# A change to a kernel

A Trainium2 kernel in raw Bass. Each change is traced through the code before it is run; then its result is given, and at the end why.

## The inputs

From the reference program:

~~~python
kernel_name = 'mk_decoder_postln_d2_seqx_r8_21abf2'
~~~

The reference program's inputs, by name, type and shape:

~~~text
x: float32 [2, 512, 128]
ctx_768: float32 [2, 77, 96]
mask_1x1xSxS2_bk0: bool [1, 1, 512, 77]
L0_attn_ln_g: float32 [128]
L0_attn_ln_b: float32 [128]
L0_attn_Wq: float32 [128, 128]
L0_attn_bq: float32 [128]
L0_attn_Wk: float32 [128, 128]
L0_attn_bk: float32 [128]
L0_attn_Wv: float32 [128, 128]
L0_attn_bv: float32 [128]
L0_attn_Wo: float32 [128, 128]
L0_attn_bo: float32 [128]
L0_xattn_ln_gamma: float32 [128]
L0_xattn_ln_beta: float32 [128]
L0_xattn_Wq: float32 [128, 1024]
L0_xattn_Wkv: float32 [96, 2048]
L0_xattn_Wo: float32 [1024, 128]
L0_xattn_bo: float32 [128]
L0_ffn_shared_w1: float32 [512, 128]
L0_ffn_shared_b1: float32 [512]
L0_ffn_shared_w2: float32 [128, 512]
L0_ffn_shared_b2: float32 [128]
L0_ffn_router_w: float32 [8, 128]
L0_ffn_router_b: float32 [8]
L0_ffn_spec_w1: float32 [8, 512, 128]
L0_ffn_spec_b1: float32 [8, 512]
L0_ffn_spec_w2: float32 [8, 128, 512]
L0_ffn_spec_b2: float32 [8, 128]
L1_attn_ln_w: float32 [128]
L1_attn_ln_b: float32 [128]
L1_attn_Wq: float32 [128, 128]
L1_attn_Wk: float32 [128, 128]
L1_attn_Wv: float32 [128, 256]
L1_attn_Wb: float32 [128, 4]
L1_attn_o_norm_w: float32 [64]
L1_attn_Wo: float32 [256, 128]
L1_xattn_Wq: float32 [128, 128]
L1_xattn_bq: float32 [128]
L1_xattn_Wk: float32 [96, 128]
L1_xattn_bk: float32 [128]
L1_xattn_Wv: float32 [96, 128]
L1_xattn_bv: float32 [128]
L1_xattn_Wo: float32 [128, 128]
L1_xattn_bo: float32 [128]
L1_xattn_ln_gamma: float32 [128]
L1_xattn_ln_beta: float32 [128]
L1_ffn_gate_w: float32 [8, 128]
L1_ffn_expert_gate: float32 [8, 352, 128]
L1_ffn_expert_up: float32 [8, 352, 128]
L1_ffn_expert_down: float32 [8, 128, 352]
L1_ffn_shared_gate: float32 [352, 128]
L1_ffn_shared_up: float32 [352, 128]
L1_ffn_shared_down: float32 [128, 352]
~~~

## The kernel

This version passes the check below. Parts that the changes do not touch are left out, as marked.

~~~python
import numpy as np
import concourse.bass as bass
from concourse import mybir
from contextlib import ExitStack
FP = mybir.dt.float32
U32 = mybir.dt.uint32
I32 = mybir.dt.int32
U8 = mybir.dt.uint8
F16 = mybir.dt.float16
ALU = mybir.AluOpType
ACT = mybir.ActivationFunctionType
AX = mybir.AxisListType
P = 128
B, S, D = 2, 512, 128
HT = S // P
NT = B * HT
CTX, CD = 77, 96
XH, XD = 16, 64
XI = XH * XD
E = 8
NE = E + 1
F0 = 512
C0 = F0 // P
F1 = 352
F1C = [(0, 128), (128, 128), (256, 96)]
GH, GK, GV = 4, 32, 64
CH = 32
NC = S // CH
NM = HT * GH
EH = 16
EP = EH * CTX
EK = (EP + P - 1) // P
ARENA = 17600
XS, WS, HS = 2.0 ** 10, 2.0 ** 6, 2.0 ** 4
PASSES = ((0, 0), (0, 1), (1, 0))
WG = 3
MAGIC = float(0x5F3759DF)
COLS = ["a_g", "a_b", "a_bq", "a_bk", "a_bv", "x_g", "x_b", "d_g", "d_b", "e_bq", "d_on"]
ROWS = [("a_bo", 128), ("x_bo", 128), ("f_b2", 128), ("e_bq", 128), ("e_bk", 128), ("e_bv", 128),
        ("e_bo", 128), ("e_g", 128), ("e_b", 128), ("f_rb", 8)]
ROFF = {}
# ... lines 42 to 45 left out
RTOT = _o
TABS = [("ident", 128), ("head8", 128), ("low_incl", 32),
        ("blk_neg", 128), ("head4", GH), ("ehead", EH), ("iota", 8), ("vmask", EK * 144)]
TOFF = {}
# ... lines 50 to 53 left out
TTOT = _o
def program(nc, a):
    ctx = ExitStack()
    with ctx:
        def sb(name, shape, dt=FP):
            return ctx.enter_context(nc.sbuf_tensor(name, shape, dt))
        def sem(name):
            return ctx.enter_context(nc.semaphore(name))
        ps = ctx.enter_context(nc.psum_tensor("ps", [P, 8, 512], FP))
# ... lines 63 to 74 left out
        w2f = sb("w2f", [P, NE * F0])
# ... lines 76 to 82 left out
        we = sb("we", [P, 2, 128])
        wekv = sb("wekv", [CD, 256])
        def tab(n):
            return tabs[:, TOFF[n][0]:TOFF[n][0] + TOFF[n][1]]
        def row(n):
            return rows[:, ROFF[n][0]:ROFF[n][0] + ROFF[n][1]]
        def col(n):
            return cols[:, COLS.index(n):COLS.index(n) + 1]
        ident = tab("ident")
        z = sb("z", [P, NT, D])
        xT = sb("xT", [P, B * S])
        res = sb("res", [P, NT, D])
# ... lines 95 to 98 left out
        arena = sb("arena", [P, ARENA])
# ... lines 100 to 105 left out
        class Carve:
            def __init__(self):
                self.at = 0
            def __call__(self, *dims):
                n = int(np.prod(dims))
                v = arena[:, self.at:self.at + n]
                self.at += n
                assert self.at <= ARENA, self.at
                names = " ".join(f"d{i}" for i in range(len(dims)))
                if len(dims) > 1:
                    v = v.rearrange(f"p ({names}) -> p {names}", **{f"d{i}": d for i, d in enumerate(dims) if i})
                return v
        cut = Carve()
# ... lines 119 to 121 left out
        cut = Carve()
        b_q = cut(8, 512)
        b_s = cut(3, XH * CTX)
        assert cut.at >= 3 * B * S + 3 * S + 3 * B * S
        b_kT = cut(8, B, 2, CTX)
        b_v = cut(B, XI)
# ... lines 128 to 130 left out
        cut = Carve()
# ... lines 132 to 145 left out
        mbd = w1f[:, 0:2 * NM * 128].rearrange("p (m j) -> p m j", j=128)
        ybd = w2f[:, 0:2 * NM * 128].rearrange("p (m j) -> p m j", j=128)
        d_T = wx[:, 0:3072].rearrange("p (b w n) -> p b w n", b=2, w=3)
        d_wT = wx[:, 3072:4096].rearrange("p (b n) -> p b n", b=2)
        e_kv = z[0:CTX, :, :].rearrange("p t d -> p (t d)")[:, 0:B * 272].rearrange(
            "p (b n) -> p b n", b=B)
        e_k1 = xT[:, 0:B * CTX].rearrange("p (b k) -> p b k", b=B)
        flat = hid[:, :, :, :].rearrange("p a c n -> p (a c n)")
        e_sq = flat[0:CTX, 0:B * 128].rearrange("p (b n) -> p b n", b=B)
        e_kT = flat[:, 0:B * EP].rearrange("p (b n) -> p b n", b=B)
        e_p = w1f[:, 0:2 * EP].rearrange("p (a n) -> p a n", a=2)
        e_q = w1f[:, B * EP:B * EP + 1024].rearrange("p (b n) -> p b n", b=B)
        e_o = w1f[:, B * EP + 1024:B * EP + 1280].rearrange("p (b n) -> p b n", b=2)
        e_oT = w1f[:, B * EP + 1280:B * EP + 1536].rearrange("p (b n) -> p b n", b=2)
        e_vb = w2f[:, 0:B * EK * 144].rearrange("p (b k n) -> p b k n", b=B, k=EK)
        e_pT = w2f[:, B * EK * 144:B * EK * 144 + EK * 128].rearrange("p (k n) -> p k n", k=EK)
        VG = [(b, k, min(k + 3, EK)) for b in range(B) for k in range(0, EK, 3)]
        FD = NE * 2 * F1
        FW = FD + NE * 3 * D
        f_gu = arena[:, 0:FD].bitcast(F16).rearrange("p (s e f) -> p s e f", s=2, e=NE)
        f_dn = arena[:, FD:FW].bitcast(F16).rearrange("p (s e f) -> p s e f", s=2, e=NE)
        xs, hp = [], []
        for at0 in (0, FW):
            n = at0 + B * S
            xs.append(arena[:, at0:n].bitcast(F16).rearrange("p (b s n) -> p b s n", b=B, s=2))
            hp.append(arena[:, n:n + 4096 if not at0 else n + 3072].bitcast(F16).rearrange(
                "p (a s c n) -> p a s c n", a=2, s=2, n=512))
        SPLITS = []
        for name, dst, w in (("w1", w1, F0), ("w2", w2, F0), ("f_gu", f_gu, 2 * F1), ("f_dn", f_dn, 3 * D)):
            for k in range(0, NE, WG):
                n = len(SPLITS)
                if name in ("w1", "w2"):
                    stage = hid[:, n % 2, :, :].rearrange("p c n -> p (c n)")[:, 0:WG * w]
                else:
                    o = FW + (n - 6) % 3 * WG * 2 * F1
                    stage = arena[:, o:o + WG * w]
                SPLITS.append((a[name][:, k:k + WG, :], stage.rearrange("p (e f) -> p e f", e=WG),
                               dst[:, :, k:k + WG, :]))
        sems = {}
        def s(name):
            if name not in sems:
                sems[name] = sem(name)
            return sems[name]
        LOADS = [("x", res[:, :, :], a["x"].rearrange("(t p) d -> p t d", p=P)),
# ... lines 190 to 202 left out
                 ("wdo", wdo[:, :, :], a["wdo"]),
                 ("we", we[:, :, :], a["we"]),
                 ("wekv", wekv[:, :], a["wekv"]),
                 ("spread", spread[:, :], a["spread"])]
        def need(eng, *names):
            for n in names:
                eng.wait_ge(s("in_" + n), 16)
        A, X, F, G, EX, H = range(6)
        def turn_bank(use, half):
            return 4 * half + 3 if use == EX else 6 + half
        def nth(use, half):
            return 2 * use + half + 1
        def tok(half):
            return slice(half * S, half * S + S)
        def til(half):
            return slice(half * HT, half * HT + HT)
        NI = NT + 3
        RING = []
# ... lines 221 to 227 left out
        RAT = {e: n for n, e in enumerate(RING)}
        def ring(n):
            return 3 + n % 3
        def ringed(kind, i, r):
            return 1 + sum(e[0] != "y" for e in RING[:RAT[(kind, i, r)]])
        def ring_free(eng, n):
            if n >= 3:
                kind, i, r = RING[n - 3]
                if kind == "y":
                    eng.wait_ge(s("b_yadd"), i + 1)
                else:
                    eng.wait_ge(s("b_ringed"), ringed(kind, i, r))
        def r_l(half):
            return sm[:, 64 + 32 * half:96 + 32 * half].rearrange("p (t e) -> p t e", e=E)
        def r_e(half):
            return sm[:, 160 + 32 * half:192 + 32 * half].rearrange("p (t e) -> p t e", e=E)
        block = ctx.enter_context(nc.Block())
        @block.sync
        def _(sp):
            for name, dst, src in LOADS:
                sp.dma_start(dst, src).then_inc(s("in_" + name), 16)
            for n, (src, stage, _) in enumerate(SPLITS):
                if n in (2, 3, 4, 5, 9, 10, 11):
                    sp.wait_ge(s("w_split"), n - 1 if n < 6 else n - 2)
                if n == 6:
                    sp.wait_ge(s("z_ready"), nth(EX, 1))
                sp.dma_start(stage, src).then_inc(s("in_split%d" % n), 16)
            for half in range(2):
                sp.wait_ge(s("out_ready"), half + 1)
                sp.dma_start(a["out"].rearrange("(t p) d -> p t d", p=P)[:, til(half), :],
                             res[:, til(half), :]).then_inc(s("stored"), 16)
            sp.wait_ge(s("stored"), 32)
        @block.gpsimd
        def _(pool):
# ... lines 262 to 264 left out
            def split(n):
                _, stage, dst = SPLITS[n]
                pool.wait_ge(s("in_split%d" % n), 16)
                scale = wscale[:, 0:1].unsqueeze(1).to_broadcast(list(stage.shape))
                nc.gpsimd.tensor_tensor(dst[:, 0], stage, scale, ALU.mult)
                nc.gpsimd.tensor_tensor(stage, stage, scale, ALU.mult).then_inc(s("w_high"), 1)
                pool.wait_ge(s("w_high"), n + 1)
                nc.gpsimd.tensor_tensor(dst[:, 1], stage, dst[:, 0], ALU.subtract).then_inc(s("w_split"), 1)
# ... lines 273 to 321 left out
            for n, (b, k0, k1) in enumerate(VG):
                pool.wait_ge(s("e_spread"), n + 1)
                nc.gpsimd.tensor_tensor(e_vb[:, b, k0:k1, :], e_vb[:, b, k0:k1, :], vm[:, k0:k1, :],
                                        ALU.mult).then_inc(s("e_vb"), 1)
            for n in range(6, 12):
                split(n)
# ... lines 328 to 334 left out
        def _(act):
            def turn(use, half, g=None, b=None):
                act.wait_ge(s("turned"), nth(use, half))
                kw = dict(scale=col(g), bias=col(b)) if g else {}
                nc.scalar.activation(xT[:, tok(half)], ps[:, turn_bank(use, half), :], ACT.Identity, **kw).then_inc(
                    s("xT_ready"), 1)
# ... lines 341 to 369 left out
            for i in range(NI):
# ... lines 371 to 377 left out
                if 2 <= i < NT + 2:
                    for r in range(4):
                        n = RAT[("pT", i - 2, r)]
                        act.wait_ge(s("b_ring"), n + 1)
                        nc.scalar.activation(
                            b_pT[0:CTX, 4 * r:4 * r + 4, :],
                            ps[0:CTX, ring(n), :].rearrange("p (j n) -> p j n", j=4),
                            ACT.Copy).then_inc(s("b_ringed"), 1)
                if 3 <= i:
                    for r in range(2):
                        n = RAT[("oT", i - 3, r)]
                        act.wait_ge(s("b_ring"), n + 1)
                        nc.scalar.activation(b_oT[:, 4 * r:4 * r + 4, :],
                                             ps[:, ring(n), :].rearrange("p (j n) -> p j n", j=4),
                                             ACT.Copy).then_inc(s("b_ringed"), 1)
                if i < NT:
                    act.wait_ge(s("b_sub"), i + 1)
                    nc.scalar.activation(b_s[:, i % 3, :], b_s[:, i % 3, :], ACT.Exp).then_inc(
                        s("b_exp"), 1)
            def split_x(which, half):
                use = (F, H)[which]
                turn(use, half)
                act.wait_ge(s("xT_ready"), nth(use, half))
                if which:
                    act.wait_ge(s("w_split"), 12)
                nc.scalar.activation(xs[which][:, half, 0, :], xT[:, tok(half)], ACT.Copy, scale=XS).then_inc(
                    s("x_high"), 1)
            def r_exp(which, half):
                act.wait_ge(s("r_shift"), 2 * which + half + 1)
                nc.scalar.activation(r_e(half), r_e(half), ACT.Exp).then_inc(s("r_exp"), 1)
# ... lines 408 to 449 left out
            for half in range(2):
                for w in range(3):
                    act.wait_ge(s("d_turn_ps"), 3 * half + w + 1)
                    nc.scalar.activation(d_T[:, half, w, :], ps[:, 4 * half + w, :], ACT.Copy).then_inc(
                        s("d_turn"), 1)
            act.wait_ge(s("d_ab"), 1)
            nc.scalar.activation(d_P.rearrange("p (b t) i -> p b t i", b=8),
                                 ps[:, :, 0:256].rearrange("p b (t w i) -> p b t w i", t=HT, w=2)[:, :, :, 1, :],
                                 ACT.Copy).then_inc(s("d_pt"), 1)
            act.wait_ge(s("e_kT_ps"), 1)
            nc.scalar.activation(e_k1, ps[:, 0, 0:B * CTX].rearrange("p (b k) -> p b k", b=B),
                                 ACT.Copy).then_inc(s("e_k1"), 1)
            for half in range(2):
                act.wait_ge(s("d_uw_ps"), half + 1)
                uw = ps[:, 4 * half:4 * half + 4, 0:384].rearrange("p t (h w) -> p t h w", h=GH)
                for t in range(HT):
                    nc.scalar.activation(d_u[:, half, t, :, :], uw[:, t, :, 0:GV], ACT.Copy)
                    ins = nc.scalar.activation(d_w[:, half, t, :].rearrange("p (h k) -> p h k", h=GH),
                                               uw[:, t, :, GV:96], ACT.Copy)
                ins.then_inc(s("d_uw"), 1)
            for half in range(2):
                act.wait_ge(s("d_wT_ps"), half + 1)
                nc.scalar.activation(d_wT[:, half, :], ps[:, 4 * half, :], ACT.Copy).then_inc(s("d_wT"), 1)
            for t in range(HT):
                act.wait_ge(s("d_o_ps"), t + 1)
                o = ps[:, 6 + t % 2, :].rearrange("p (b n) -> p b n", b=2)
                nc.scalar.activation(d_o[:, :, t, :, :].rearrange("p b h w -> p b (h w)"), o, ACT.Copy)
                nc.scalar.activation(d_sq[:, :, t, :, :].rearrange("p b h w -> p b (h w)"), o,
                                     ACT.Square).then_inc(s("d_sq"), 1)
            for n, (b, k0, k1) in enumerate(VG):
                act.wait_ge(s("e_vb_ps"), n + 1)
                nc.scalar.activation(e_vb[:, b, k0:k1, :],
                                     ps[:, 4 + n % 2, 0:144 * (k1 - k0)].rearrange("p (k n) -> p k n", n=144),
                                     ACT.Copy).then_inc(s("e_spread"), 1)
            for half in range(2):
                for w in range(2):
                    act.wait_ge(s("d_oT_ps"), 2 * half + w + 1)
                    nc.scalar.activation(d_T[:, half, w, :], ps[:, 4 * half + w, :], ACT.Copy).then_inc(
                        s("d_oT"), 1)
            act.wait_ge(s("e_kT"), 2)
            for half in range(2):
                turn(EX, half)
                act.wait_ge(s("e_q_ps"), half + 1)
                nc.scalar.activation(e_q[:, half, :], ps[:, 2 * half, :], ACT.Identity,
                                     bias=col("e_bq")).then_inc(s("e_q"), 1)
            for i in range(NT + 2):
                if i < NT:
                    act.wait_ge(s("e_sc"), i + 1)
                    act.wait_ge(s("e_scale"), i // HT + 1)
                    nc.scalar.activation(e_p[:, i % 2, :].rearrange("p (i k) -> p i k", i=4),
                                         ps[:, 0:4, 0:4 * CTX], ACT.Exp,
                                         scale=sm[:, 256 + i:257 + i]).then_inc(s("e_exp"), 1)
                if 1 <= i <= NT:
                    for r in range(3):
                        n = 3 * (i - 1) + r
                        m = 4 if r < 2 else 2
                        act.wait_ge(s("e_pT_ps"), n + 1)
                        if r < 2:
                            ins = nc.scalar.activation(e_pT[:, 4 * r:4 * r + 4, :],
                                                       ps[:, 4 + n % 2, :].rearrange("p (k n) -> p k n", k=4),
                                                       ACT.Copy)
                        else:
                            nc.scalar.activation(e_pT[:, 8, :], ps[:, 4 + n % 2, 0:128], ACT.Copy)
                            ins = nc.scalar.activation(e_pT[0:EP - 9 * 128, 9, :],
                                                       ps[0:EP - 9 * 128, 4 + n % 2, 128:256], ACT.Copy)
                        ins.then_inc(s("e_pT"), 1)
                if 2 <= i:
                    t = i - 2
                    act.wait_ge(s("e_oT_ps"), t + 1)
                    nc.scalar.activation(e_oT[:, t % 2, :], ps[:, 6 + t % 2, 256:384], ACT.Copy).then_inc(
                        s("e_oT"), 1)
            split_x(1, 0)
            r_exp(1, 0)
            def f_high(n):
                g, c = divmod(n, 3)
                w = F1C[c][1]
                act.wait_ge(s("f_h"), n + 1)
                if g >= 2:
                    act.wait_ge(s("f_y"), g - 1)
                nc.scalar.activation(hp[1][0:w, g % 2, 0, c, :], hid[0:w, g % 2, c, :], ACT.Copy).then_inc(
                    s("f_high"), 1)
            for n in range(6 * NE):
                g, c = divmod(n, 3)
                w = F1C[c][1]
                if g >= 2:
                    act.wait_ge(s("f_low"), n - 5)
# ... lines 536 to 545 left out
        def _(dve):
            done = [0]
            def link(ins):
                done[0] += 1
                ins.then_inc(s("dve_chain"), 1)
                dve.wait_ge(s("dve_chain"), done[0])
            def bc(ap, shape):
                return ap.to_broadcast(shape)
            def inv_sqrt(v, y, w):
                link(nc.vector.tensor_scalar(w.bitcast(U32), v.bitcast(U32), 1, None,
                                             ALU.logical_shift_right))
                link(nc.vector.tensor_scalar(y.bitcast(I32), w.bitcast(I32), -1.0, MAGIC, ALU.mult, ALU.add))
                for _ in range(3):
                    link(nc.vector.tensor_tensor(w, y, y, ALU.mult))
                    link(nc.vector.scalar_tensor_tensor(w, w, -0.5, v, ALU.mult, ALU.mult))
                    link(nc.vector.scalar_tensor_tensor(y, w, 1.5, y, ALU.add, ALU.mult))
            def norm(src, dst, half):
                for t in range(HT * half, HT * half + HT):
                    ins = nc.vector.bn_stats(bn6[:, t, :], src[:, t, :])
                link(ins)
                for t in range(HT * half, HT * half + HT):
                    ins = nc.vector.bn_aggr(bn2[:, t, :], bn6[:, t, :])
                link(ins)
                v, w, y = rt[:, 0, 0:HT], rt[:, 1, 0:HT], rt[:, 2, 0:HT]
                link(nc.vector.tensor_scalar(v, bn2[:, til(half), 1], 1e-5, None, ALU.add))
                inv_sqrt(v, y, w)
                for t in range(HT):
                    ins = nc.vector.tensor_scalar(dst[:, HT * half + t, :], src[:, HT * half + t, :],
                                                  bn2[:, HT * half + t, 0:1], y[:, t:t + 1],
                                                  ALU.subtract, ALU.mult)
                return ins
            def rowb(n, k):
                return row(n).unsqueeze(1).to_broadcast([P, k, ROFF[n][1]])
            def shift(which, half, extra):
                L, Ex = r_l(half), r_e(half)
                dve.wait_ge(s("r_logit"), 2 * which + half + 1)
                lp = ps[:, 6 + half, 0:HT * E].rearrange("p (t e) -> p t e", e=E)
                if extra is None:
                    link(nc.vector.tensor_copy(L, lp))
                else:
                    link(nc.vector.tensor_tensor(L, lp, rowb(extra, HT), ALU.add))
                m = sm[:, 300:304]
                link(nc.vector.tensor_reduce(m, L, AX.X, ALU.max))
                nc.vector.tensor_tensor(Ex, L, m.unsqueeze(2).to_broadcast([P, HT, E]),
                                        ALU.subtract).then_inc(s("r_shift"), 1)
# ... lines 591 to 623 left out
            for half in range(2):
                norm(res, z, half).then_inc(s("z_ready"), 1)
            need(dve, "rows")
            for half in range(2):
# ... lines 628 to 645 left out
            def join(half, bank, name, n):
                dve.wait_ge(s(name), n)
                link(nc.vector.tensor_tensor(pre[:, til(half), :],
                                             ps[:, bank, :].rearrange("p (t d) -> p t d", t=HT),
                                             pre[:, til(half), :], ALU.add))
            for half in range(2):
                join(half, 3 * half + 1, "a_y", half + 1)
            for half in range(2):
                link(norm(pre, res, half))
                norm(res, z, half).then_inc(s("z_ready"), 1)
                link(nc.vector.tensor_tensor(pre[:, til(half), :], res[:, til(half), :], rowb("x_bo", HT),
                                             ALU.add))
            def low_x(which, half):
                dve.wait_ge(s("x_high"), 2 * which + half + 1)
                nc.vector.scalar_tensor_tensor(xs[which][:, half, 1, :], xT[:, tok(half)], XS,
                                               xs[which][:, half, 0, :], ALU.mult, ALU.subtract).then_inc(
                    s("x_low"), 1)
            def to_experts(half):
                norm(pre, res, half).then_inc(s("z_ready"), 1)
                dve.wait_ge(s("z_ready"), nth(F, half))
                link(nc.vector.tensor_tensor(pre[:, til(half), :], res[:, til(half), :],
                                             rowb("f_b2", HT), ALU.add))
# ... lines 668 to 711 left out
            def gather(which, half, e, bank):
                for t in range(HT * half, HT * half + HT):
                    y = ps[:, bank, 128 * (t % HT):128 * (t % HT) + 128]
                    if e == 0:
                        ins = nc.vector.scalar_tensor_tensor(pre[:, t, :], y, 1.0 / (WS * HS), pre[:, t, :],
                                                             ALU.mult, ALU.add)
                    else:
                        ins = nc.vector.scalar_tensor_tensor(pre[:, t, :], y, comb[:, t, e - 1:e],
                                                             pre[:, t, :], ALU.mult, ALU.add)
                return ins
            def c_low(g):
                for c in range(C0):
                    dve.wait_ge(s("c_high"), C0 * g + c + 1)
                    nc.vector.scalar_tensor_tensor(hp[0][:, g % 2, 1, c, :], hid[:, g % 2, c, :], HS,
                                                   hp[0][:, g % 2, 0, c, :], ALU.mult,
                                                   ALU.subtract).then_inc(s("c_low"), 1)
            route(0, 0, 0.0)
            def twice(half):
                nc.vector.tensor_tensor(pre[:, til(half), :], res[:, til(half), :], res[:, til(half), :],
                                        ALU.add)
            c_low(0)
            for half in range(2):
                for e in range(NE):
# ... lines 735 to 751 left out
                    if g == NE + 2:
                        norm(res, z, 0).then_inc(s("z_ready"), 1)
                    if g == NE + 3:
                        twice(0)
            link(norm(pre, res, 1))
            norm(res, z, 1).then_inc(s("z_ready"), 1)
            twice(1)
            for half in range(2):
# ... lines 760 to 808 left out
            def at(buf, off, *dims):
                row_len = int(np.prod(buf.shape[1:]))
                return bass.AP(tensor=buf[:, :].tensor, offset=off,
                               ap=[[row_len, P]] + [list(d) for d in dims])
# ... lines 813 to 830 left out
                        def piece(v, n):
                            buf, o, si, sk, sj, sg = v
                            if g > ni:
                                return at(buf, o + si * n, (sg, g), (sk, nk), (sj, nj))
                            return at(buf, o + sg * n, (si, ni), (sk, nk), (sj, nj))
# ... lines 836 to 856 left out
            def d_square_sums(t):
                dve.wait_ge(s("d_sq"), t + 1)
                return nc.vector.tensor_reduce(vv.rearrange("p (b t h) -> p b t h", b=2, t=HT)[:, :, t, :],
                                               d_sq[:, :, t, :, :], AX.X, ALU.add)
            def d_less_ws(t):
                dve.wait_ge(s("d_ws"), t + 1)
                u = d_u[:, :, t, :, :].rearrange("p b h w -> p b (h w)")
                nc.vector.tensor_tensor(u, u, ps[:, 4 + t % 2, :].rearrange("p (b n) -> p b n", b=2),
                                        ALU.subtract).then_inc(s("d_u"), 1)
# ... lines 866 to 885 left out
            for half in range(2):
                join(half, 4 * half + 2, "d_y", half + 1)
                norm(pre, res, half).then_inc(s("z_ready"), 1)
            for half in range(2):
                dve.wait_ge(s("e_qt_ps"), half + 1)
# ... lines 891 to 894 left out
            for half in range(2):
# ... lines 896 to 901 left out
                nc.vector.tensor_scalar(sm[:, 256 + HT * half:260 + HT * half], yy, 8.0 ** -0.5, None,
                                        ALU.mult).then_inc(s("e_scale"), 1)
                link(nc.vector.tensor_tensor(pre[:, til(half), :], qp, rowb("e_bo", HT), ALU.add))
            def e_tail(half, step):
                hs = til(half)
                if step == 0:
                    link(norm(pre, z, half))
                elif step == 1:
                    link(nc.vector.tensor_tensor(z[:, hs, :], z[:, hs, :], rowb("e_g", HT), ALU.mult))
                    link(nc.vector.tensor_tensor(z[:, hs, :], z[:, hs, :], rowb("e_b", HT), ALU.add))
                    link(nc.vector.tensor_tensor(pre[:, hs, :], z[:, hs, :], res[:, hs, :], ALU.add))
                else:
                    norm(pre, res, half).then_inc(s("z_ready"), 1)
                    dve.wait_ge(s("z_ready"), nth(H, half))
                    link(nc.vector.tensor_copy(pre[:, hs, :], res[:, hs, :]))
            for i in range(NT + 2):
                if 1 <= i <= NT:
                    t = i - 1
                    dve.wait_ge(s("e_pv"), t + 1)
                    den = rt[:, t % 2, 16:32]
                    link(nc.vector.reciprocal(den, ps[:, 6 + t % 2, 128:144]))
                    nc.vector.tensor_tensor(e_o[:, t % 2, :].rearrange("p (h d) -> p h d", h=EH),
                                            ps[:, 6 + t % 2, 0:128].rearrange("p (h d) -> p h d", h=EH),
                                            den.unsqueeze(2).to_broadcast([P, EH, 8]),
                                            ALU.mult).then_inc(s("e_o"), 1)
                if 2 <= i:
                    t = i - 2
                    dve.wait_ge(s("e_y"), t + 1)
                    nc.vector.tensor_tensor(pre[:, t, :], ps[:, 6 + t % 2, 384:512], pre[:, t, :],
                                            ALU.add).then_inc(s("e_yadd"), 1)
                    dve.wait_ge(s("e_yadd"), t + 1)
                    if HT <= i - 1 < HT + 3:
                        e_tail(0, i - 1 - HT)
            low_x(1, 0)
            shift(1, 0, None)
            def f_acc(g):
                dve.wait_ge(s("f_y"), g + 1)
                gather(1, g // NE, g % NE, 4 + g % 2).then_inc(s("f_acc"), 1)
                dve.wait_ge(s("f_acc"), g + 1)
                if g == NE or g == 2 * NE - 1:
                    norm(pre, res, g // NE if g > NE else 0).then_inc(s("out_ready"), 1)
            for g in range(2 * NE):
                for c in range(3):
                    n = 3 * g + c
                    w = F1C[c][1]
                    dve.wait_ge(s("f_silu"), n + 1)
                    dve.wait_ge(s("f_up_ps"), n + 1)
                    nc.vector.scalar_tensor_tensor(hid[0:w, g % 2, c, :], ps[0:w, 2 * (n % 2) + 1, :],
# ... lines 950 to 955 left out
                if 1 <= g <= 3:
                    e_tail(1, g - 1)
                if g == 5:
                    low_x(1, 1)
# ... lines 960 to 962 left out
            f_acc(2 * NE - 1)
        @block.tensor
        def _(pe):
            mm = nc.tensor.matmul
            def turn(use, half, src):
                pe.wait_ge(s("z_ready"), nth(use, half))
                for t in range(HT):
                    ins = nc.tensor.transpose(ps[:, turn_bank(use, half), 128 * t:128 * t + 128],
                                              src[:, HT * half + t, :], ident)
                ins.then_inc(s("turned"), 1)
            need(pe, "tabs")
            for half in range(2):
                turn(A, half, z)
            need(pe, "wa")
            for half in range(2):
                pe.wait_ge(s("xT_ready"), nth(A, half))
                for j in range(3):
                    mm(ps[:, 3 * half + j, :], wa[:, j, :], xT[:, tok(half)], start=True, stop=True).then_inc(
                        s("a_qkv_ps"), 1)
            for half in range(2):
                pe.wait_ge(s("a_prod"), half + 1)
                mm(ps[:, 3 * half, :], tab("head8"), a_prod[:, tok(half)], start=True, stop=True).then_inc(
                    s("a_gap"), 1)
            need(pe, "ctxT", "wxkv")
# ... lines 987 to 1009 left out
            def b_queries(half):
                if half == 0:
                    pe.wait_ge(s("xT_ready"), nth(X, 0))
                for r in range(8):
                    n = RAT[("q", half, r)]
                    ring_free(pe, n)
                    mm(ps[:, ring(n), :], wxq[:, 128 * r:128 * r + 128], xT[:, tok(half)],
                       start=True, stop=True).then_inc(s("b_ring"), 1)
            def b_scores(t):
                if t % HT == 0:
                    pe.wait_ge(s("b_ringed"), ringed("q", t // HT, 7))
                if t >= 1:
                    pe.wait_ge(s("b_max"), t)
                for r in range(8):
                    ins = mm(ps[:, r // 3, 2 * CTX * (r % 3):2 * CTX * (r % 3 + 1)],
                             b_q[:, r, 128 * (t % HT):128 * (t % HT) + 128],
                             b_kT[:, r, t // HT, :, :].rearrange("p a k -> p (a k)"), start=True, stop=True)
                ins.then_inc(s("b_sc"), 1)
            def b_turn_p(t):
                pe.wait_ge(s("b_exp"), t + 1)
                for r in range(4):
                    n = RAT[("pT", t, r)]
                    ring_free(pe, n)
                    for j in range(4):
                        h = 4 * r + j
                        ins = nc.tensor.transpose(ps[0:CTX, ring(n), 128 * j:128 * j + 128],
                                                  b_s[:, t % 3, CTX * h:CTX * h + CTX], ident)
                    ins.then_inc(s("b_ring"), 1)
            def b_values(t):
                pe.wait_ge(s("b_ringed"), ringed("pT", t, 3))
                if t >= 1:
                    pe.wait_ge(s("b_o"), t)
                else:
                    pe.wait_ge(s("xT_ready"), nth(X, 1))
                for h in range(XH):
                    ins = mm(ps[:, 6 + h // 8, XD * (h % 8):XD * (h % 8) + XD], b_pT[0:CTX, h, :],
                             b_v[0:CTX, t // HT, XD * h:XD * h + XD], start=True, stop=True)
                ins.then_inc(s("b_pv"), 1)
            def b_turn_o(t):
                pe.wait_ge(s("b_o"), t + 1)
                for r in range(2):
                    n = RAT[("oT", t, r)]
                    ring_free(pe, n)
                    for j in range(4):
                        k = 128 * (4 * r + j)
                        ins = nc.tensor.transpose(ps[:, ring(n), 128 * j:128 * j + 128],
                                                  b_o[:, t % 2, k:k + 128], ident)
                    ins.then_inc(s("b_ring"), 1)
            def b_project(t):
                n = RAT[("y", t, 0)]
                if t == 0:
                    need(pe, "wxo")
                ring_free(pe, n)
                pe.wait_ge(s("b_ringed"), ringed("oT", t, 1))
                for k in range(8):
                    ins = mm(ps[:, ring(n), 0:128], b_oT[:, k, :], wxo[:, k, :], start=(k == 0), stop=(k == 7))
                ins.then_inc(s("b_ring"), 1)
# ... lines 1067 to 1083 left out
            def logits(which, half):
                pe.wait_ge(s("xT_ready"), nth(H if which else F, half))
                for t in range(HT):
                    ins = mm(ps[:, 6 + half, E * t:E * t + E],
                             xT[:, S * half + 128 * t:S * half + 128 * t + 128], router[:, which, :],
                             start=True, stop=True)
                ins.then_inc(s("r_logit"), 1)
            need(pe, "router", "fb2")
            logits(0, 0)
            def c_hidden(g):
                half, e = divmod(g, NE)
                if e == 0:
                    pe.wait_ge(s("x_low"), half + 1)
                    pe.wait_ge(s("w_split"), 6)
                for c in range(C0):
                    if g >= 1:
                        pe.wait_ge(s("c_h"), C0 * (g - 1) + c + 1)
                    for i, (p, q) in enumerate(PASSES):
                        ins = mm(ps[:, c, :], w1[:, p, e, 128 * c:128 * c + 128], xs[0][:, half, q, :],
                                 start=(i == 0), stop=(i == 2))
                    ins.then_inc(s("c_h_ps"), 1)
# ... lines 1105 to 1117 left out
            def d_project(half):
                pe.wait_ge(s("xT_ready"), nth(G, half))
                if half == 0:
                    need(pe, "wd")
                    pe.wait_ge(s("c_h"), C0 * 2 * NE)
                for t in range(HT):
                    mm(ps[:, 4 * half + t, :], xT[:, S * half + 128 * t:S * half + 128 * t + 128],
                       wd[:, 0:512], start=True, stop=True).then_inc(s("d_qkv"), 1)
            def d_betas(half):
                pe.wait_ge(s("d_silu"), HT * half + 1)
                for t in range(HT):
                    ins = mm(ps[:, 4 * half, 4 * t:4 * t + 4],
                             xT[:, S * half + 128 * t:S * half + 128 * t + 128], wd[:, 512:516],
                             start=True, stop=True)
                ins.then_inc(s("d_beta_ps"), 1)
# ... lines 1133 to 1214 left out
            def d_new(n):
                t, c = divmod(n, 4)
                q = slice(CH * c, CH * c + CH)
                if n >= 2:
                    pe.wait_ge(s("d_state"), n - 1)
                for b in range(2):
                    for h in range(GH):
                        mm(ps[GK * h:GK * h + GK, 2 * (n % 2) + b, 0:GV], d_qk[q, b, t, 4 + h, :],
                           d_u[q, b, t, h, :], start=True, stop=False, tile_position=(CH * c, GK * h),
                           skip_group_check=True)
# ... lines 1225 to 1241 left out
            def d_within(t):
                if t == 0:
                    pe.wait_ge(s("d_pbd"), 1)
                pe.wait_ge(s("d_u"), t + 1)
                for b in range(2):
                    for h in range(GH):
                        k = GV * (GH * b + h)
                        ins = mm(ps[:, 6 + t % 2, k:k + GV], pbd[:, NM * b + HT * h + t, :], d_u[:, b, t, h, :],
                                 start=False, stop=True, skip_group_check=True)
                ins.then_inc(s("d_o_ps"), 1)
            pe.wait_ge(s("d_wT"), 2)
            d_new(0)
            for n in range(NC - 1):
# ... lines 1255 to 1257 left out
                for b in range(2):
                    ins = mm(ps[:, 2 * (n % 2) + b, 0:GV], mbd[:, NM * b + HT * c + t, :], d_S[:, n, b, :],
                             start=False, stop=True, skip_group_check=True)
                ins.then_inc(s("d_step"), 1)
                if n + 1 < NC - 1:
# ... lines 1263 to 1270 left out
            for n, (b, k0, k1) in enumerate(VG):
                if n >= 2:
                    pe.wait_ge(s("e_spread"), n - 1)
                for k in range(k0, k1):
                    ins = mm(ps[:, 4 + n % 2, 144 * (k - k0):144 * (k - k0) + 144],
                             spread[:, 128 * k:128 * k + 128], e_kv[:, b, 128:272], start=True, stop=True)
                ins.then_inc(s("e_vb_ps"), 1)
            pe.wait_ge(s("d_wdo"), 1)
            for half in range(2):
# ... lines 1280 to 1282 left out
                for w in range(2):
                    for t in range(HT):
                        ins = nc.tensor.transpose(
                            ps[:, 4 * half + w, 128 * t:128 * t + 128],
                            d_o[:, half, t, 2 * w:2 * w + 2, :].rearrange("p h d -> p (h d)"), ident)
                    ins.then_inc(s("d_oT_ps"), 1)
                pe.wait_ge(s("d_oT"), 2 * half + 2)
# ... lines 1290 to 1294 left out
                ins.then_inc(s("d_y"), 1)
            need(pe, "we")
            for half in range(2):
                turn(EX, half, res)
                pe.wait_ge(s("xT_ready"), nth(EX, half))
                mm(ps[:, 2 * half, :], we[:, 0, :], xT[:, tok(half)], start=True, stop=True).then_inc(
                    s("e_q_ps"), 1)
                for t in range(HT):
                    ins = mm(ps[:, 2 * half + 1, 128 * t:128 * t + 128],
                             xT[:, S * half + 128 * t:S * half + 128 * t + 128], we[:, 0, :],
                             start=True, stop=True)
                ins.then_inc(s("e_qt_ps"), 1)
            pe.wait_ge(s("e_q"), 2)
            pe.wait_ge(s("e_qt"), 2)
            pe.wait_ge(s("e_kT"), 2)
            pe.wait_ge(s("e_vb"), len(VG))
            for i in range(NT + 2):
                if i < NT:
                    if i >= 1:
                        pe.wait_ge(s("e_exp"), i)
                    half, t = divmod(i, HT)
                    for k in range(4):
                        ins = mm(ps[:, k, 0:4 * CTX], e_q[:, half, 128 * t:128 * t + 128],
                                 e_kT[:, half, 4 * CTX * k:4 * CTX * (k + 1)], start=True, stop=True)
                    ins.then_inc(s("e_sc"), 1)
                if 1 <= i <= NT:
                    t = i - 1
                    pe.wait_ge(s("e_exp"), t + 1)
                    for r in range(3):
                        n = 3 * t + r
                        if n >= 2:
                            pe.wait_ge(s("e_pT"), n - 1)
                        for k in range(4 * r, min(4 * r + 4, EK)):
                            w = min(128, EP - 128 * k)
                            ins = nc.tensor.transpose(ps[0:w, 4 + n % 2, 128 * (k - 4 * r):128 * (k - 4 * r) + 128],
                                                      e_p[:, t % 2, 128 * k:128 * k + w], ident)
                        ins.then_inc(s("e_pT_ps"), 1)
                if 2 <= i:
                    t = i - 2
                    pe.wait_ge(s("e_o"), t + 1)
                    nc.tensor.transpose(ps[:, 6 + t % 2, 256:384], e_o[:, t % 2, :], ident).then_inc(
                        s("e_oT_ps"), 1)
                if 1 <= i <= NT:
                    t = i - 1
                    pe.wait_ge(s("e_pT"), 3 * t + 3)
                    if t >= 2:
                        pe.wait_ge(s("e_yadd"), t - 1)
                    for k in range(EK):
                        w = min(128, EP - 128 * k)
                        ins = mm(ps[:, 6 + t % 2, 0:144], e_pT[0:w, k, :], e_vb[0:w, t // HT, k, :],
                                 start=(k == 0), stop=(k == EK - 1))
                    ins.then_inc(s("e_pv"), 1)
                if 2 <= i:
                    t = i - 2
                    pe.wait_ge(s("e_oT"), t + 1)
                    mm(ps[:, 6 + t % 2, 384:512], e_oT[:, t % 2, :], we[:, 1, :], start=True,
                       stop=True).then_inc(s("e_y"), 1)
            pe.wait_ge(s("e_yadd"), NT)
            turn(H, 0, res)
            logits(1, 0)
            def f_hidden(g):
                half, e = divmod(g, NE)
                if e == 0:
                    pe.wait_ge(s("x_low"), 2 + half + 1)
                for c, (f, w) in enumerate(F1C):
                    n = 3 * g + c
                    for up, free, full in ((0, "f_silu", "f_gate_ps"), (1, "f_h", "f_up_ps")):
                        if n >= 2:
                            pe.wait_ge(s(free), n - 1)
                        for i, (p, q) in enumerate(PASSES):
                            ins = mm(ps[0:w, 2 * (n % 2) + up, :], f_gu[:, p, e, F1 * up + f:F1 * up + f + w],
                                     xs[1][:, half, q, :], start=(i == 0), stop=(i == 2))
                        ins.then_inc(s(full), 1)
            def f_out(g):
# ... lines 1369 to 1379 left out
                ins.then_inc(s("f_y"), 1)
            pe.wait_ge(s("e_exp"), NT)
            for g in range(2 * NE + 1):
                if g < 2 * NE:
# ... lines 1384 to 1386 left out
                if g == 5:
                    turn(H, 1, res)
                    logits(1, 1)
def tables():
# ... lines 1391 to 1393 left out
    t = {}
    t["ident"] = np.eye(P)
    t["head8"] = p[:, None] // 8 == p[None, :] // 8
    t["low_incl"] = j[:, None] <= k[None, :]
# ... lines 1398 to 1400 left out
    t["iota"] = np.broadcast_to(np.arange(E), (P, E))
    r = np.arange(EK * P)
    h = np.concatenate([np.arange(P) // 8, np.arange(EH)])
    vm = (r[:, None] // CTX == h[None, :]) & (r[:, None] < EP)
# ... lines 1405 to 1408 left out
def kernel(**inputs):
# ... lines 1410 to 1448 left out
    for name, v in a.items():
        v = np.ascontiguousarray(v)
        arrays["in_" + name] = v
        args[name] = nc.dram_tensor("in_" + name, v.shape, mybir.dt.from_np(v.dtype), kind="ExternalInput").ap()
    args["out"] = nc.dram_tensor("out_x", (B * S, D), FP, kind="ExternalOutput").ap()
# ... lines 1454 to 1457 left out
~~~

## The check

Each version is built for the chip and then run in the instruction-level simulator with its race detector on. The run must end, and the outputs must be finite and agree with the reference within bounds. A version can fail by a data race, a semaphore race, a deadlock, NaN or inf, wrong values, a read of memory that it has not written, or a refusal by the build. The simulator fills memory that was never written with NaN and refuses most reads of bytes that still belong to an earlier tile.

## Change 1, to the kernel above

~~~diff
--- before.py
+++ after.py
@@ -158,12 +158,15 @@
         e_o = w1f[:, B * EP + 1024:B * EP + 1280].rearrange("p (b n) -> p b n", b=2)
         e_oT = w1f[:, B * EP + 1280:B * EP + 1536].rearrange("p (b n) -> p b n", b=2)
         e_vb = w2f[:, 0:B * EK * 144].rearrange("p (b k n) -> p b k n", b=B, k=EK)
-        e_pT = w2f[:, B * EK * 144:B * EK * 144 + EK * 128].rearrange("p (k n) -> p k n", k=EK)
+        e_pT = [v.rearrange("p (k n) -> p k n", k=EK)
+                for v in (w2f[:, B * EK * 144:B * EK * 144 + EK * 128],
+                          arena[:, ARENA - EK * 128:ARENA])]
         VG = [(b, k, min(k + 3, EK)) for b in range(B) for k in range(0, EK, 3)]
         FD = NE * 2 * F1
         FW = FD + NE * 3 * D
         f_gu = arena[:, 0:FD].bitcast(F16).rearrange("p (s e f) -> p s e f", s=2, e=NE)
         f_dn = arena[:, FD:FW].bitcast(F16).rearrange("p (s e f) -> p s e f", s=2, e=NE)
+        assert FW + 3 * WG * 2 * F1 <= ARENA - EK * 128
         xs, hp = [], []
         for at0 in (0, FW):
             n = at0 + B * S
@@ -492,32 +495,34 @@
                 act.wait_ge(s("e_q_ps"), half + 1)
                 nc.scalar.activation(e_q[:, half, :], ps[:, 2 * half, :], ACT.Identity,
                                      bias=col("e_bq")).then_inc(s("e_q"), 1)
-            for i in range(NT + 2):
+            for i in range(NT + 3):
                 if i < NT:
                     act.wait_ge(s("e_sc"), i + 1)
                     act.wait_ge(s("e_scale"), i // HT + 1)
                     nc.scalar.activation(e_p[:, i % 2, :].rearrange("p (i k) -> p i k", i=4),
                                          ps[:, 0:4, 0:4 * CTX], ACT.Exp,
                                          scale=sm[:, 256 + i:257 + i]).then_inc(s("e_exp"), 1)
+                if 3 <= i:
+                    t = i - 3
+                    act.wait_ge(s("e_oT_ps"), t + 1)
+                    nc.scalar.activation(e_oT[:, t % 2, :], ps[:, 6 + t % 2, 256:384], ACT.Copy).then_inc(
+                        s("e_oT"), 1)
                 if 1 <= i <= NT:
+                    t = i - 1
+                    if t >= 2:
+                        act.wait_ge(s("e_pv"), t - 1)
                     for r in range(3):
-                        n = 3 * (i - 1) + r
-                        m = 4 if r < 2 else 2
+                        n = 3 * t + r
                         act.wait_ge(s("e_pT_ps"), n + 1)
                         if r < 2:
-                            ins = nc.scalar.activation(e_pT[:, 4 * r:4 * r + 4, :],
+                            ins = nc.scalar.activation(e_pT[t % 2][:, 4 * r:4 * r + 4, :],
                                                        ps[:, 4 + n % 2, :].rearrange("p (k n) -> p k n", k=4),
                                                        ACT.Copy)
                         else:
-                            nc.scalar.activation(e_pT[:, 8, :], ps[:, 4 + n % 2, 0:128], ACT.Copy)
-                            ins = nc.scalar.activation(e_pT[0:EP - 9 * 128, 9, :],
+                            nc.scalar.activation(e_pT[t % 2][:, 8, :], ps[:, 4 + n % 2, 0:128], ACT.Copy)
+                            ins = nc.scalar.activation(e_pT[t % 2][0:EP - 9 * 128, 9, :],
                                                        ps[0:EP - 9 * 128, 4 + n % 2, 128:256], ACT.Copy)
                         ins.then_inc(s("e_pT"), 1)
-                if 2 <= i:
-                    t = i - 2
-                    act.wait_ge(s("e_oT_ps"), t + 1)
-                    nc.scalar.activation(e_oT[:, t % 2, :], ps[:, 6 + t % 2, 256:384], ACT.Copy).then_inc(
-                        s("e_oT"), 1)
             split_x(1, 0)
             r_exp(1, 0)
             def f_high(n):
@@ -914,9 +919,9 @@
                     norm(pre, res, half).then_inc(s("z_ready"), 1)
                     dve.wait_ge(s("z_ready"), nth(H, half))
                     link(nc.vector.tensor_copy(pre[:, hs, :], res[:, hs, :]))
-            for i in range(NT + 2):
-                if 1 <= i <= NT:
-                    t = i - 1
+            for i in range(NT + 3):
+                if 2 <= i < NT + 2:
+                    t = i - 2
                     dve.wait_ge(s("e_pv"), t + 1)
                     den = rt[:, t % 2, 16:32]
                     link(nc.vector.reciprocal(den, ps[:, 6 + t % 2, 128:144]))
@@ -924,14 +929,14 @@
                                             ps[:, 6 + t % 2, 0:128].rearrange("p (h d) -> p h d", h=EH),
                                             den.unsqueeze(2).to_broadcast([P, EH, 8]),
                                             ALU.mult).then_inc(s("e_o"), 1)
-                if 2 <= i:
-                    t = i - 2
+                if 3 <= i:
+                    t = i - 3
                     dve.wait_ge(s("e_y"), t + 1)
                     nc.vector.tensor_tensor(pre[:, t, :], ps[:, 6 + t % 2, 384:512], pre[:, t, :],
                                             ALU.add).then_inc(s("e_yadd"), 1)
                     dve.wait_ge(s("e_yadd"), t + 1)
-                    if HT <= i - 1 < HT + 3:
-                        e_tail(0, i - 1 - HT)
+                    if HT <= t + 1 < HT + 3:
+                        e_tail(0, t + 1 - HT)
             low_x(1, 0)
             shift(1, 0, None)
             def f_acc(g):
@@ -1308,7 +1313,7 @@
             pe.wait_ge(s("e_qt"), 2)
             pe.wait_ge(s("e_kT"), 2)
             pe.wait_ge(s("e_vb"), len(VG))
-            for i in range(NT + 2):
+            for i in range(NT + 3):
                 if i < NT:
                     if i >= 1:
                         pe.wait_ge(s("e_exp"), i)
@@ -1317,6 +1322,29 @@
                         ins = mm(ps[:, k, 0:4 * CTX], e_q[:, half, 128 * t:128 * t + 128],
                                  e_kT[:, half, 4 * CTX * k:4 * CTX * (k + 1)], start=True, stop=True)
                     ins.then_inc(s("e_sc"), 1)
+                if 3 <= i:
+                    t = i - 3
+                    pe.wait_ge(s("e_o"), t + 1)
+                    nc.tensor.transpose(ps[:, 6 + t % 2, 256:384], e_o[:, t % 2, :], ident).then_inc(
+                        s("e_oT_ps"), 1)
+                if 2 <= i < NT + 2:
+                    t = i - 2
+                    pe.wait_ge(s("e_pT"), 3 * t + 3)
+                    if t >= 2:
+                        pe.wait_ge(s("e_yadd"), t - 1)
+                    for k in range(EK):
+                        w = min(128, EP - 128 * k)
+                        ins = mm(ps[:, 6 + t % 2, 0:144], e_pT[t % 2][0:w, k, :], e_vb[0:w, t // HT, k, :],
+                                 start=(k == 0), stop=(k == EK - 1))
+                    ins.then_inc(s("e_pv"), 1)
+                if 3 <= i:
+                    t = i - 3
+                    pe.wait_ge(s("e_oT"), t + 1)
+                    mm(ps[:, 6 + t % 2, 384:512], e_oT[:, t % 2, :], we[:, 1, :], start=True,
+                       stop=True).then_inc(s("e_y"), 1)
+                if i == NT + 2:
+                    pe.wait_ge(s("e_yadd"), NT - 1)
+                    turn(H, 0, res)
                 if 1 <= i <= NT:
                     t = i - 1
                     pe.wait_ge(s("e_exp"), t + 1)
@@ -1329,28 +1357,6 @@
                             ins = nc.tensor.transpose(ps[0:w, 4 + n % 2, 128 * (k - 4 * r):128 * (k - 4 * r) + 128],
                                                       e_p[:, t % 2, 128 * k:128 * k + w], ident)
                         ins.then_inc(s("e_pT_ps"), 1)
-                if 2 <= i:
-                    t = i - 2
-                    pe.wait_ge(s("e_o"), t + 1)
-                    nc.tensor.transpose(ps[:, 6 + t % 2, 256:384], e_o[:, t % 2, :], ident).then_inc(
-                        s("e_oT_ps"), 1)
-                if 1 <= i <= NT:
-                    t = i - 1
-                    pe.wait_ge(s("e_pT"), 3 * t + 3)
-                    if t >= 2:
-                        pe.wait_ge(s("e_yadd"), t - 1)
-                    for k in range(EK):
-                        w = min(128, EP - 128 * k)
-                        ins = mm(ps[:, 6 + t % 2, 0:144], e_pT[0:w, k, :], e_vb[0:w, t // HT, k, :],
-                                 start=(k == 0), stop=(k == EK - 1))
-                    ins.then_inc(s("e_pv"), 1)
-                if 2 <= i:
-                    t = i - 2
-                    pe.wait_ge(s("e_oT"), t + 1)
-                    mm(ps[:, 6 + t % 2, 384:512], e_oT[:, t % 2, :], we[:, 1, :], start=True,
-                       stop=True).then_inc(s("e_y"), 1)
-            pe.wait_ge(s("e_yadd"), NT)
-            turn(H, 0, res)
             logits(1, 0)
             def f_hidden(g):
                 half, e = divmod(g, NE)
~~~

### Trace

1. The hunks, in order.
 - Views: `e_pT` becomes a list. Entry 0 is the old w2f region and entry 1 is `arena[:, ARENA - EK*128:ARENA]`. An assert on `FW` is added.
 - ACT loop: `NT + 3` trips. The `e_oT` copy moves to t = i-3 and goes ahead of the `e_pT` copies, which write `e_pT[t % 2]` after a new wait on `e_pv`.
 - DVE loop: `NT + 3` trips, with `e_o` at t = i-2 and `e_yadd` at t = i-3. The `e_tail` index is rewritten.
 - PE loop: `NT + 3` trips. The order is scores(i), oT(i-3), values(i-2), y(i-3), then `turn(H, 0, res)` on the last trip, then the e_p turns (i-1). `e_yadd >= NT` before the H turn becomes `NT - 1`.

2. Sizes. EP = 1232 and EK = 10, so one `e_pT` is 1280 words and entry 1 is arena 16320:17600. FD = 9·704 = 6336 and FW = 6336 + 3456 = 9792. The assert is 9792 + 3·2112 = 16128 <= 16320, which holds. `xs[1]` is 9792:10816 and `hp[1]` is 10816:13888. The split stages with n >= 6 start at 9792, 11904 or 14016 and end by 16128. Nothing printed for the experts touches 16320 and above. No allocation grows.

3. Can an earlier phase still own the arena top when ACT first writes `e_pT[1]` (t=1)? The printed carve is followed by d-phase buffers on left-out lines.
 - The d results reach `res` through `join(... "d_y" ...)` and `norm(...).then_inc(s("z_ready"), 1)`. PE `turn(EX, half, res)` waits for z_ready 9 and 10, so the d reads feeding it are over.
 - Pool's earlier work precedes its `e_vb` increments, and PE waits `e_vb >= len(VG)` before the loop.
 - The copy itself waits on `e_pT_ps`, later on PE.
 - `qp`, read by the DVE add of `e_bo`, cannot be placed: it is defined in left-out lines. Its half-1 read is not ordered with the t=1 copy by a printed wait. No printed line puts it in the arena, so this stays a residual doubt only.

4. Are unwritten bytes of `e_pT[1]` read? ACT writes k = 0..8 on 128 partitions and `[0:EP - 9 * 128, 9, :]`, which is 80 partitions. Values read `e_pT[t % 2][0:w, k, :]` with w = 128 for k <= 8 and w = 80 for k = 9. The two match.

5. First trips on PE.
 - i=0: scores(0).
 - i=1: scores(1) after e_exp 1, then turns(0) with n = 0,1,2; n=2 waits e_pT >= 1.
 - i=2: scores(2), values(0) after e_pT 3 into bank 6, turns(1) with n = 3,4,5.
 - i=3: scores(3), oT(0) after e_o 1, values(1) after e_pT 6 into bank 7, y(0) after e_oT 1, turns(2).

 ACT at i=3 does exp(3), e_oT(0), then, with `e_pv >= 1`, the copies for t=2 into entry 0. DVE at i=2 does e_o(0) after e_pv 1; at i=3 it does e_o(1), then yadd(0).

6. Does any cycle of waits close? Take a middle trip, i = 6.
 - PE scores(6) need e_exp 6, which is ACT trip 5's first step. oT(3) needs e_o 4, DVE trip 5, which rests on values(3) of PE trip 5.
 - values(4) needs e_pT 15 (ACT trip 5) and e_yadd 3. That is yadd(2) in DVE trip 5, from y(2) of PE trip 5. y(3) needs e_oT 4, made in ACT trip 6 after exp(6), which needs only scores(6).
 - turns(5) need e_pT 14 and more, from ACT trips 5 and 6. ACT's copies of t=5 wait e_pv 4, values(3), PE trip 5.

 Every wait points back to an earlier trip or to an earlier PE step of the same trip. No cycle appears.

7. Reuse of the two-slot buffers.
 - `e_pT[t % 2]` at t overwrites t-2; `e_pv >= t - 1` says values(t-2) has completed.
 - `e_p[:, i % 2]`: exp(i) waits for scores(i), which PE issues after turns(i-2) in trip i-1. The Trainium skill's TensorE page states that matmuls start and complete in program order, and transposes are matmuls, so those reads are over.
 - `e_o[:, t % 2]`: DVE at t waits e_pv t+1. values(t) in PE trip t+2 follows oT(t-2) of trip t+1.
 - `e_oT[:, t % 2]`: ACT at t waits oT(t) in trip t+3, after y(t-2) of trip t+1.
 - `den` in `rt[:, t % 2, 16:32]`: oT(t-2) waited for e_o, so its read is finished before e_pv t+1 arrives.

 All five close.

8. PSUM banks. The skill's PSUM page says two engines on one bank and quadrant collide even on different columns.
 - For bank 6 + t%2 the chain is values(t), DVE e_o, PE oT, ACT e_oT, PE y, DVE yadd, then values(t+2) behind `e_yadd >= t + 1 - 2`. Each link has a wait.
 - The interleaved PE work uses the other parity: in trip 6, oT(3) and y(3) are in bank 7 and values(4) is in bank 6. So `start` of y(3) cannot clear the bits of the open group of values(4).
 - Banks 4 and 5 keep the `e_pT >= n - 1` wait; banks 0 to 3 keep `e_exp >= i`.

9. The last trips, and the lowered wait. PE i=9 does oT(6), values(7) (needing e_pT 24 and e_yadd 6), then y(6). PE i=10 does oT(7) and y(7), then `e_yadd >= 7` and `turn(H, 0, res)` into bank 6.
 - Is bank 6 free? Its last use is t=6, and e_yadd 7 counts yadd(6). t=7 sits in bank 7.
 - `turn` waits z_ready nth(10,...): use H = 5, half 0, gives 11. DVE's `e_tail(0, 2)` fires when t+1 = 6, at t = 5, DVE trip 8, before yadd(6). No stall.
 - Steps 0 and 1 fire at t = 3 and 4. The norm over tokens 0..3 therefore follows yadd(3).

10. Who now protects bank 7, where yadd(7) may still read? `logits(1, 0)` uses bank 6. `turn(H, 1, res)` at g=5 uses bank 7 and waits z_ready 12, raised by `e_tail(1, 2)` after `dve.wait_ge(s("e_yadd"), t + 1)` for t=7. The gathers use banks 4 and 5, whose last e-phase reads are under e_pT 24. f_out's body is partly left out; `f_acc` reads only `4 + g % 2`.

11. `split_x(1, 0)` on ACT overwrites xT tok(0) after `turned` 11; the EX reads of xT are earlier on PE. DVE writes of `hid` over `e_kT` wait f_up_ps, issued after scores(7). `e_pv` now has two waiting engines, which only read a rising count. The name `t` is reassigned before each use on PE and ACT, and scores use `half, t` before it changes.

12. Forecast: no fault found. The riskiest new access is ACT's write to the arena top. Its reuse is closed by `act.wait_ge(s("e_pv"), t - 1)`, and its start by the z_ready and e_vb chain. The lowered `e_yadd` wait is closed by bank parity. The left-out home of `qp` remains open.

Verdict before the run: it passes the check (chance of passing: 89 in 100).

### Result

The version passed the check.

## Why change 1 passed

A near version deadlocked:

~~~text
DeadlockException: Deadlock detected!
simulate(): machine quiescent with 27 timeline(s) still parked — deadlock:
  core 0 I-1079: parked on SemWait { wait: SyncWait { sync_type: semaphore, id: 197, ant_name: Some("e_pT_ps"), wait_mode: sem_ge_imm, wait_value: Some(7), wait_reg: None }, receive_overhead_ns: 8 }
  core 0 I-260: parked on SemWait { wait: SyncWait { sync_type: semaphore, id: 152, ant_name: Some("f_high"), wait_mode: sem_ge_imm, wait_value: Some(1), wait_reg: None }, receive_overhead_ns: 35 }
[cut]
~~~

From that version to this one:

~~~diff
--- before.py
+++ after.py
@@ -503,4 +503,9 @@
                                          ps[:, 0:4, 0:4 * CTX], ACT.Exp,
                                          scale=sm[:, 256 + i:257 + i]).then_inc(s("e_exp"), 1)
+                if 3 <= i:
+                    t = i - 3
+                    act.wait_ge(s("e_oT_ps"), t + 1)
+                    nc.scalar.activation(e_oT[:, t % 2, :], ps[:, 6 + t % 2, 256:384], ACT.Copy).then_inc(
+                        s("e_oT"), 1)
                 if 1 <= i <= NT:
                     t = i - 1
@@ -519,9 +524,4 @@
                                                        ps[0:EP - 9 * 128, 4 + n % 2, 128:256], ACT.Copy)
                         ins.then_inc(s("e_pT"), 1)
-                if 3 <= i:
-                    t = i - 3
-                    act.wait_ge(s("e_oT_ps"), t + 1)
-                    nc.scalar.activation(e_oT[:, t % 2, :], ps[:, 6 + t % 2, 256:384], ACT.Copy).then_inc(
-                        s("e_oT"), 1)
             split_x(1, 0)
             r_exp(1, 0)
~~~

The change holds most narrowly in the Activation loop's order. On PE, trip i runs `oT(i-3)`, the values of i-2, then y(i-3), which waits `pe.wait_ge(s("e_oT"), t + 1)`. Only after that do the `e_p` transposes of i-1 raise `e_pT_ps`. The Activation engine must therefore make the `e_oT` copy before it waits for those transposes. The block `if 3 <= i:` with `act.wait_ge(s("e_oT_ps"), t + 1)` stands ahead of `if 1 <= i <= NT:`, so it does.

The near version had that block after the `e_pT` copies. Trip 3 is the first with both blocks: t = 2 gives n = 6, and the copy waits `e_pT_ps` >= 7. That is the printed parked wait. PE raises the seventh count only after y(0), which needs `e_oT` >= 1, and that increment came behind the parked copy. The PE side of the cycle is not in the cut message; it follows from the PE code, which the two versions share. The parked `f_high` wait is of a later phase and is not part of this cycle.

The rule comes from the code: each engine's block runs its printed waits in order, so a producer placed behind a wait on its own consumer's later work never runs. Slot reuse is held by `act.wait_ge(s("e_pv"), t - 1)`. Nothing here was run on a chip.

The trace in hindsight. Step 6 decided it: it placed the `e_oT` increment "in ACT trip 6 after exp(6)", ahead of the `e_pT` copies, which is exactly what the near version lacked. Several details are false, none of which changes the verdict. Step 6 says exp(6) "needs only scores(6)"; it also waits `e_scale` >= 6 // 4 + 1 = 2, an increment made before the DVE loop, so no cycle follows. Step 9 writes "z_ready nth(10,...)"; the call is `nth(5, 0)`, which is 11, the value it then uses. Step 8 gives the wait of values(t+2) as `e_yadd >= t + 1 - 2`; the code's `t - 1`, taken at t+2, is t + 1, which is what covers yadd(t). Step 8 also calls the group of values(4) open at y(3), though PE issues its last matmul before y(3), and the "tokens 0..3" of step 9 are tiles 0..3. Steps 3 and 12 rested on left-out lines for `qp`; the pass shows that the race detector found no conflict at the arena top, without printing where `qp` lies.

To carry over. When a pipeline stage is delayed by one trip and PE's blocks are reordered, check on the first trip that runs all blocks that the other engine serves PE's waits in PE's new order, here `e_oT` before the `e_pT` copies.
